# A change to a kernel

A Trainium2 kernel in Tile for eight cores. Each change is traced through the code before it is run; then its result is given, and at the end why.

## The inputs

From the reference program:

~~~python
kernel_name = 'mk_seq_preln_d1_jaxref_r8_d156d5'
~~~

The reference program's inputs, by name, type and shape, before any split over the cores:

~~~text
L0_attn_x: bfloat16 [8, 256, 128]
L0_attn_WQ: bfloat16 [1024, 128]
L0_attn_bQ: bfloat16 [1024]
L0_attn_WK: bfloat16 [1024, 128]
L0_attn_bK: bfloat16 [1024]
L0_attn_WV: bfloat16 [1024, 128]
L0_attn_bV: bfloat16 [1024]
L0_attn_WO: bfloat16 [128, 1024]
L0_attn_bO: bfloat16 [128]
L0_attn_Wg: bfloat16 [1024, 128]
L0_attn_bg: bfloat16 [1024]
L0_attn_alpha_logit: bfloat16 [16, 64]
L0_attn_ln_gamma: bfloat16 [128]
L0_attn_ln_beta: bfloat16 [128]
L0_ffn_W1: bfloat16 [8, 512, 128]
L0_ffn_W2: bfloat16 [8, 128, 512]
L0_ffn_Wr: bfloat16 [8, 128]
~~~

## The kernel

This version passes the check below.

~~~python
import concourse.bass as bass
from concourse import mybir
from concourse.masks import make_identity
BF = mybir.dt.bfloat16
F32 = mybir.dt.float32
I32 = mybir.dt.int32
AF = mybir.ActivationFunctionType
OP = mybir.AluOpType
CORES = ("core_a", "core_b", "hbm")
EPS = 1e-5
NT = 8
NG = 4
E, F = 8, 512
def input_shard_spec():
    return {"L0_attn_x": (CORES, None, None)}
def kernel(tc, ins, outs):
    nc = tc.nc
    with tc.sbuf_pool(name="sb", bufs=1) as sb, tc.psum_pool(name="ps", bufs=1) as ps:
        with tc.manual_schedule():
            body(tc, nc, ins, outs, sb, ps)
def body(tc, nc, ins, outs, sb, ps):
    V, S, G, P = nc.vector, nc.scalar, nc.gpsimd, nc.tensor
    out = outs[0]
    def tile(shape, dt, name):
        return sb.tile(shape, dt, name=name)
    def pproj(name, shape=(128, 2, 256), dt=F32):
        return ps.tile(list(shape), dt, name=name, tag="proj", bufs=4)
    x_sb = tile([128, 2, 128], BF, "x_sb")
    pk1 = tile([8, 128], BF, "pk1")
    pk2 = tile([2, 128], BF, "pk2")
    bias = tile([128, 1024], BF, "bias")
    bvo = tile([128, 1152], BF, "bvo")
    bvb = tile([128, 512], BF, "bvb")
    warm = tile([128, 512], BF, "warm")
    wr = tile([8, 128], BF, "wr")
    wT = {n: tile([128, 1, 1024], BF, n + "T") for n in ("WQ", "WK", "WV", "Wg")}
    woT = tile([128, 8, 128], BF, "woT")
    w1T = tile([128, 1, E * F], BF, "w1T")
    w2T = tile([128, 4, E * 128], BF, "w2T")
    def row(n):
        return ins[n].rearrange("(o c) -> o c", o=1)
    V.memset(bias[:].bitcast(F32), 0.0)
    V.memset(warm[:].bitcast(F32), 0.0)
    nc.sync.dma_start(out=x_sb[:], in_=ins["L0_attn_x"][0].rearrange("(j p) d -> p j d", p=128))
    nc.scalar.preload_act_table_set("natural_log_exp_and_others")
    nc.scalar.dma_start(out=pk1[:], in_=ins["L0_attn_alpha_logit"].rearrange("h i -> (h i)").rearrange("(n p) -> n p", p=128))
    S.copy(bvo[:].bitcast(F32).rearrange("p (a s) -> p a s", a=3), warm[:, 0:384].bitcast(F32).unsqueeze(1).to_broadcast([128, 3, 192]))
    nc.scalar.dma_start(out=pk2[0:1, :], in_=row("L0_attn_ln_gamma"))
    nc.scalar.dma_start(out=pk2[1:2, :], in_=row("L0_attn_ln_beta"))
    for n in ("WQ", "WK", "WV", "Wg"):
        nc.sync.dma_start_transpose(out=wT[n][:], in_=ins["L0_attn_" + n][:, :])
    nc.sync.dma_start(out=wr[:], in_=ins["L0_ffn_Wr"][:, :])
    nc.sync.dma_start(out=bvo[0:1, 1024:1152], in_=row("L0_attn_bO"))
    nc.sync.dma_start_transpose(out=woT[:], in_=ins["L0_attn_WO"][:, :])
    nc.sync.dma_start(out=bvb[:], in_=row("L0_attn_bV")[:, 0:512].to_broadcast([128, 512]))
    nc.sync.dma_start_transpose(out=w1T[:], in_=ins["L0_ffn_W1"].rearrange("e f d -> (e f) d"))
    nc.sync.dma_start_transpose(out=w2T[:], in_=ins["L0_ffn_W2"].rearrange("e d f -> (e d) f"))
    def causal(a, pattern):
        G.affine_select(out=a, in_=a, pattern=pattern, compare_op=OP.is_ge, fill=0.0, base=0, channel_multiplier=-1)
    def zero(eng, ap):
        eng.memset(ap.bitcast(F32), 0.0)
    KS = [tile([128, 4, 4, 2, 64], BF, f"KS{i}") for i in range(2)]
    KL = tile([128, NT, 2, 64], BF, "KL")
    vb = tile([128, 1], F32, "vb")
    V.memset(vb[:], EPS * EPS)
    mhalf = tile([128, 4], F32, "mhalf")
    V.memset(mhalf[:], -0.5)
    zero(V, KS[0][:].rearrange("p a j q s -> p (a j q s)"))
    ident = tile([128, 128], BF, "ident")
    make_identity(nc, ident[:])
    io8 = tile([128, 8], F32, "io8")
    for r, n in ((0, "bQ"), (64, "bK"), (32, "bg"), (96, "bg")):
        G.dma_start(out=bias[r:r + 1, :], in_=row("L0_attn_" + n))
    G.dma_start(out=bvo[0:1, 0:1024], in_=row("L0_attn_bV"))
    mask = tile([128, 128], BF, "mask")
    AA = tile([128, 3, 2, NT, 128], BF, "AA")
    def stile(name):
        return ps.tile([128, 512], F32, name=name, tag="S", bufs=4)
    wps = stile("wps")
    def keep_warm(n):
        for i in range(n):
            P.matmul(wps[:], warm[:, 0:128], warm[:], start=True, stop=True)
    keep_warm(3)
    def bmm(o, rows, i, k, start):
        P.matmul(o, bias[rows, k * 128:(k + 1) * 128], ident[rows, i:i + 1].to_broadcast([rows.stop - rows.start, 128]),
                 start=start, stop=False, skip_group_check=True)
    ROW = {"WQ": 0, "Wg": 32, "WK": 64}
    def biases(c, *names, g=None):
        jobs = [(n, ROW[n], c) for n in names] + ([("g", 96, g)] if g is not None else [])
        t = {n: pproj("p", (128, 4, 128)) for n, _, _ in jobs}
        for u in range(4):
            for n, i, cc in jobs:
                bmm(t[n][:, u, :], slice(0, 96) if len(jobs) == 1 else slice(i, i + 32), i, 4 * cc + u, u == 0)
        return t
    st = tile([128, 2, 6], F32, "st")
    mv = tile([128, 2, 2], F32, "mv")
    lnv = tile([128, 2], F32, "lnv")
    rr = tile([128, 2, 2], F32, "rr")
    nla = tile([128, 8], F32, "nla")
    xn = tile([128, 2, 128], BF, "xn")
    gbf = tile([128, 2], F32, "gbf")
    lgf = tile([128, 8], F32, "lgf")
    sq = tile([128, 7, 8], F32, "sq")
    r8 = tile([128, 8], F32, "r8")
    Ef = tile([128, NT, 74], F32, "Ef")
    V.memset(Ef[:, :, 8:9], 1.0)
    zero(V, AA[:, 0, 1, :, :])
    xnT = tile([128, 256], BF, "xnT")
    wrT = tile([128, 8], BF, "wrT")
    Et = tile([128, NT, 74], BF, "Et")
    Ft = tile([128, NT, 72], BF, "Ft")
    def square(i):
        V.tensor_tensor(out=sq[:, i], in0=sq[:, i - 1], in1=sq[:, i - 1], op=OP.mult)
    def widen(lo, n, by):
        V.tensor_tensor(out=Ef[:, :, lo:lo + n], in0=Ef[:, :, 8:8 + n], in1=by.unsqueeze(2).to_broadcast([128, NT, n]), op=OP.mult)
    def flip(lo, hi):
        G.tensor_copy(Ft[:, :, 65 - hi:65 - lo], Ef[:, :, lo + 8:hi + 8][:, :, ::-1])
    sc = tile([128, 2, 2], F32, "sc")
    v1 = tile([128, 2], F32, "v1")
    def rstd(j):
        S.activation(lnv[:, j:j + 1], mv[:, j, 1:2], AF.Ln, scale=1.0 + EPS, bias=vb[:])
        if j == 0:
            S.activation(nla[:], lgf[:], AF.Exp, scale=-1.0)
        S.activation(rr[:, 0, j:j + 1], lnv[:, j:j + 1], AF.Exp, scale=-0.5)
    def normal(j):
        V.tensor_scalar(out=xn[:, j, :], in0=x_sb[:, j, :], scalar1=mv[:, j, 0:1], scalar2=rr[:, 0, j:j + 1],
                        op0=OP.subtract, op1=OP.mult)
    def transposed(j):
        pT = pproj("pT", (128, 128), BF) if j else ps.tile([128, 128], BF, name="pT", tag="S", bufs=4)
        P.transpose(pT[:], xn[:, j, :], ident[:])
        c = slice(j * 128, (j + 1) * 128)
        if j:
            return lambda: S.activation(xnT[:, c], pT[:], AF.Identity, scale=gbf[:, 0:1], bias=gbf[:, 1:2])
        return lambda: V.tensor_scalar(out=xnT[:, c], in0=pT[:], scalar1=gbf[:, 0:1], scalar2=gbf[:, 1:2], op0=OP.mult, op1=OP.add)
    pk1T = pproj("pk1T", (128, 8), BF)
    P.transpose(pk1T[:], pk1[:], ident[0:8, 0:8])
    keep_warm(3)
    pk2T = pproj("pk2T", (128, 2), BF)
    P.transpose(pk2T[:], pk2[:], ident[0:2, 0:2])
    V.bn_stats(out=st[:, 0, :], in_=x_sb[:, 0, :])
    V.bn_stats(out=st[:, 1, :], in_=x_sb[:, 1, :])
    V.bn_aggr(out=mv[:, 0, :], in_=st[:, 0, :])
    V.tensor_scalar_max(lgf[:], pk1T[:], -9.7)
    V.bn_aggr(out=mv[:, 1, :], in_=st[:, 1, :])
    rstd(0)
    rstd(1)
    S.preload_act_table_set("silu_and_others")
    V.tensor_scalar(out=nla[:], in0=nla[:], scalar1=1.0, scalar2=None, op0=OP.add)
    V.reciprocal(sq[:, 0], nla[:])
    V.tensor_scalar(out=v1[:], in0=mv[:, :, 1], scalar1=EPS, scalar2=None, op0=OP.add)
    normal(0)
    affine0 = transposed(0)
    G.memset(mask[:], 1.0)
    causal(mask[:], [[1, 128]])
    b0 = biases(0, "WQ") | biases(0, "WK")
    square(1)
    V.tensor_copy(Ef[:, :, 9], sq[:, 0])
    V.tensor_copy(gbf[:], pk2T[:])
    square(2)
    widen(10, 2, sq[:, 1])
    square(3)
    affine0()
    V.reciprocal(r8[:], sq[:, 3])
    widen(12, 4, sq[:, 2])
    square(4)
    widen(0, 8, r8[:])
    widen(16, 8, sq[:, 3])
    square(5)
    V.tensor_copy(Et[:, :, 0:16], Ef[:, :, 0:16])
    widen(24, 16, sq[:, 4])
    G.tensor_tensor(out=rr[:, 1, :], in0=v1[:], in1=mhalf[:, 0:2], op=OP.pow)
    zero(G, KS[1][:].rearrange("p a j q s -> p (a j q s)"))
    flip(-7, 8)
    flip(8, 32)
    xl = tile([128, 2, 128], F32, "xl")
    Qr = tile([128, NT, 256], BF, "Qr")
    Kr = tile([128, NT, 256], BF, "Kr")
    Gt = tile([128, NT, 256], BF, "Gt")
    Vt = tile([128, 2, 1024], BF, "Vt")
    QA = tile([128, NT, 128], BF, "QA")
    KA = tile([128, NT, 128], BF, "KA")
    QD = tile([128, NT, 256], BF, "QD")
    QL = tile([128, NT, 2, 64], BF, "QL")
    OG = tile([128, NT, 256], BF, "OG")
    x1 = tile([128, 2, 128], F32, "x1")
    def residual():
        for j in range(2):
            G.tensor_scalar(out=xl[:, j, :], in0=x_sb[:, j, :], scalar1=sc[:, 0, j:j + 1], scalar2=sc[:, 1, j:j + 1],
                            op0=OP.mult, op1=OP.add)
    def tl(c):
        return slice(4 * c, 4 * c + 4)
    def tk(b):
        return slice(128 * b, 128 * b + 128)
    def copy(eng, dst, src):
        (S.copy if eng is S else V.tensor_copy)(dst, src)
    def wmm(o, n, k, b):
        P.matmul(o, wT[n][:, 0, k * 128:(k + 1) * 128], xnT[:, tk(b)], start=False, stop=True, skip_group_check=True)
    def project(n, b, c, t=None):
        t = (t or biases(c, n))[n]
        for u in range(4):
            wmm(t[:, u, :], n, 4 * c + u, b)
        return t
    def qproj(b, c, t=None):
        t = project("WQ", b, c, t)
        return lambda eng=S: copy(eng, Qr[:, tl(c), tk(b)], t[:])
    def kproj(b, c, t=None):
        t = project("WK", b, c, t)
        return lambda eng=S: copy(eng, Kr[:, tl(c), tk(b)], t[:])
    def gproj(b, c, t=None):
        t = project("Wg", b, c, t)
        return lambda: S.activation(Gt[:, tl(c), tk(b)], t[:], AF.Silu)
    def vproj(b, c):
        pv = stile("pv") if b else pproj("pv", (128, 512))
        o = slice(512 * c, 512 * c + 512)
        P.matmul(pv[:], ident[:, 0:1].to_broadcast([128, 128]), bvo[:, o], start=True, stop=False)
        P.matmul(pv[:], xnT[:, tk(b)], wT["WV"][:, 0, o], start=False, stop=True)
        return lambda eng=S: copy(eng, Vt[:, b, o], pv[:])
    def v10proj(pv):
        P.matmul(pv[:], xnT[:, tk(1)], wT["WV"][:, 0, 0:512], start=True, stop=True)
        S.copy(Vt[:, 1, 0:512], pv[:])
    def v10bias():
        V.tensor_tensor(out=Vt[:, 1, 0:512], in0=Vt[:, 1, 0:512], in1=bvb[:], op=OP.add)
    def tab(t, c, lo, n, blocks=None):
        v = t[:, tl(c), lo:lo + n]
        return v if blocks is None else v.unsqueeze(2).to_broadcast([128, 4, blocks, n])
    def decayD(b, c):
        a = tl(c)
        V.tensor_tensor(out=QD[:, a, tk(b)].rearrange("p a (b t) -> p a b t", t=16),
                        in0=Qr[:, a, tk(b)].rearrange("p a (b t) -> p a b t", t=16), in1=tab(Et, c, 0, 16, 8), op=OP.mult)
    def decayS(b, c, js=range(4)):
        a, i = tl(c), (2 * b + c) % 2
        k = Kr[:, a, tk(b)].rearrange("p a (h t) -> p a h t", h=2)
        for j in js:
            n = 16 * (j + 1)
            V.tensor_tensor(out=KS[i][:, :, j, :, 0:n], in0=k[:, :, :, 0:n], in1=tab(Ft, c, 56 - 16 * j, n, 2), op=OP.mult)
    def decayQL(eng, b, c):
        a = tl(c)
        eng.tensor_tensor(out=QL[:, a, b], in0=Qr[:, a, 128 * b + 64:128 * b + 128], in1=tab(Ef if eng is G else Et, c, 8, 64), op=OP.mult)
    def decayKL(eng, b, c):
        a = tl(c)
        eng.tensor_tensor(out=KL[:, a, b], in0=Kr[:, a, 128 * b:128 * b + 64], in1=tab(Ft, c, 0, 64), op=OP.mult)
    def decayK0(c):
        a = tl(c)
        G.tensor_tensor(out=KA[:, a, 64:128], in0=Kr[:, a, 64:128], in1=tab(Ft, c, 0, 64), op=OP.mult)
    def decayK1(c):
        a = tl(c)
        G.tensor_tensor(out=KA[:, a, 0:64], in0=KL[:, a, 0], in1=Et[:, a, 72:73].to_broadcast([128, 4, 64]), op=OP.mult)
    def decayQ0(eng, c):
        a = tl(c)
        eng.tensor_tensor(out=QA[:, a, 0:64], in0=Qr[:, a, 128:192], in1=tab(Et, c, 8, 64), op=OP.mult)
    def decayQ1(eng, c):
        a = tl(c)
        eng.tensor_tensor(out=QA[:, a, 64:128], in0=QL[:, a, 1], in1=Et[:, a, 72:73].to_broadcast([128, 4, 64]), op=OP.mult)
    def half(A, h):
        return A[h][:].rearrange("p (u t) -> p u t", u=4)
    def evac_act(A, i, c, h):
        S.copy(AA[:, i, h, tl(c), :], half(A, h))
    def evac_dve(A, i, c, h):
        V.copy_predicated(AA[:, i, h, tl(c), :], mask[:].bitcast(mybir.dt.uint16).unsqueeze(1).to_broadcast([128, 4, 128]), half(A, h))
    def diag(b, c, h):
        causal(AA[:, b, h, tl(c), :], [[0, 4], [1, 128]])
    def scores(b, c, warmup=0):
        A = [stile("A") for _ in range(2)]
        for _ in range(warmup):
            P.matmul(A[0][:], warm[:, 0:128], warm[:], start=True, stop=True, skip_group_check=True)
        i = (2 * b + c) % 2
        QDb = QD[:, :, tk(b)].rearrange("p a (q j t) -> p a j q t", q=2, j=4)
        for u in range(4):
            for j in range(4):
                for hh in range(2):
                    r = slice(64 * hh, 64 * hh + 64)
                    o = A[hh][:, u * 128:u * 128 + 128].rearrange("p (q j t) -> p j q t", q=2, j=4)
                    P.matmul(o[:, j], KS[i][r, u, j].rearrange("p q s -> p (q s)"), QDb[r, 4 * c + u, j], start=True, stop=True, skip_group_check=True)
        for u in range(4):
            for hh in range(2):
                r = slice(64 * hh, 64 * hh + 64)
                P.matmul(A[hh][0:64, u * 128 + 64:u * 128 + 128], KL[r, 4 * c + u, b, :], QL[r, 4 * c + u, b, :], start=True, stop=True, skip_group_check=True)
        return A
    def cross(c):
        A = [stile("X") if c else pproj("X", (128, 512)) for _ in range(2)]
        for u in range(4):
            for hh in range(2):
                r = slice(64 * hh, 64 * hh + 64)
                P.matmul(A[hh][:, u * 128:u * 128 + 128], KA[r, 4 * c + u, :], QA[r, 4 * c + u, :], start=True, stop=True, skip_group_check=True)
        return [lambda eng, h=h: copy(eng, AA[:, 2, h, tl(c), :], A[h][:].rearrange("p (u t) -> p u t", u=4)) for h in range(2)]
    def av(b, c):
        O = stile("O")[:].rearrange("p (u t) -> p u t", u=4)
        for u in range(4):
            p = 4 * c + u
            for s in range(b, -1, -1):
                for hh in range(2):
                    h = 2 * p + hh
                    P.matmul(O[64 * hh:64 * hh + 64, u, :], Vt[:, s, 64 * h:64 * h + 64], AA[:, 2 if s < b else b, hh, p, :],
                             start=s == b, stop=s == 0, skip_group_check=True)
        return lambda: V.tensor_tensor(out=OG[:, tl(c), tk(b)], in0=O, in1=Gt[:, tl(c), tk(b)], op=OP.mult)
    st2 = tile([128, 2, 6], F32, "st2")
    mv2 = tile([128, 2, 2], F32, "mv2")
    ve = tile([128, 2], F32, "ve")
    r2 = tile([128, 2], F32, "r2")
    xn2 = tile([128, 2, 128], BF, "xn2")
    x2T = tile([128, 256], BF, "x2T")
    lgt = tile([128, 2, 8], F32, "lgt")
    m8 = tile([128, 2, 8], F32, "m8")
    i8 = tile([128, 2, 8], mybir.dt.uint32, "i8")
    i8f = tile([128, 2, 8], F32, "i8f")
    w12 = tile([128, 2, 2], F32, "w12")
    dl = tile([128, 2], F32, "dl")
    gate = tile([128, 2, 8], F32, "gate")
    g2 = tile([128, 2, 8], F32, "g2")
    hT = tile([128, 2, E, 4, 128], BF, "hT")
    mine = tile([128, 2, 128], BF, "mine")
    xo = tile([128, 2, 128], F32, "xo")
    def wo(j):
        y = pproj("y", (128, 128))
        P.matmul(y[:], ident[:, 0:1].to_broadcast([128, 128]), bvo[:, 1024:1152], start=True, stop=False)
        for p in range(NT):
            P.matmul(y[:], OG[:, p, j * 128:(j + 1) * 128], woT[:, p, :], start=False, stop=p == NT - 1)
        def power():
            V.tensor_scalar(out=ve[:, j:j + 1], in0=mv2[:, j, 1:2], scalar1=EPS, scalar2=None, op0=OP.add)
            G.tensor_tensor(out=r2[:, j:j + 1], in0=ve[:, j:j + 1], in1=mhalf[:, 0:1], op=OP.pow)
        return (lambda: V.tensor_tensor(out=x1[:, j, :], in0=y[:], in1=xl[:, j, :], op=OP.add),
                lambda: V.bn_stats(out=st2[:, j, :], in_=x1[:, j, :]),
                lambda: V.bn_aggr(out=mv2[:, j, :], in_=st2[:, j, :]),
                power)
    def ln2(j):
        V.tensor_scalar(out=xn2[:, j, :], in0=x1[:, j, :], scalar1=mv2[:, j, 0:1], scalar2=r2[:, j:j + 1],
                        op0=OP.subtract, op1=OP.mult)
    def ln2t(j):
        pT = ps.tile([128, 128], BF, name="pT2", tag="S", bufs=4)
        P.transpose(pT[:], xn2[:, j, :], ident[:])
        V.tensor_copy(x2T[:, j * 128:(j + 1) * 128], pT[:])
    def router(j, between=(lambda: None, lambda: None)):
        pl = pproj("pl", (128, 8))
        P.matmul(pl[:], x2T[:, j * 128:(j + 1) * 128], wrT[:], start=True, stop=True)
        V.max(out=m8[:, j, :], in_=pl[:])
        between[0]()
        V.max_index(out=i8[:, j, :], in_max=m8[:, j, :], in_values=pl[:])
        V.tensor_tensor(out=dl[:, j:j + 1], in0=m8[:, j, 0:1], in1=m8[:, j, 1:2], op=OP.subtract)
        between[1]()
        V.tensor_copy(i8f[:, j, :], i8[:, j, :])
        S.activation(dl[:, j:j + 1], dl[:, j:j + 1], AF.Tanh, scale=0.5)
    def gates(j):
        V.tensor_scalar(out=w12[:, j, 1:2], in0=dl[:, j:j + 1], scalar1=-0.5, scalar2=0.5, op0=OP.mult, op1=OP.add)
        V.tensor_scalar(out=w12[:, j, 0:1], in0=dl[:, j:j + 1], scalar1=0.5, scalar2=0.5, op0=OP.mult, op1=OP.add)
        (V if j else G).tensor_scalar(out=g2[:, j, :], in0=io8[:], scalar1=i8f[:, j, 1:2], scalar2=w12[:, j, 1:2], op0=OP.is_equal, op1=OP.mult)
        V.tensor_scalar(out=gate[:, j, :], in0=io8[:], scalar1=i8f[:, j, 0:1], scalar2=w12[:, j, 0:1], op0=OP.is_equal, op1=OP.mult)
    def gates2(j):
        V.tensor_tensor(out=gate[:, j, :], in0=gate[:, j, :], in1=g2[:, j, :], op=OP.add)
    def f1(j, e):
        ph = stile("ph")
        for k in range(4):
            P.matmul(ph[:, k * 128:(k + 1) * 128], w1T[:, 0, e * F + k * 128:e * F + (k + 1) * 128], x2T[:, j * 128:(j + 1) * 128], start=True, stop=True)
        return lambda: S.activation(hT[:, j, e].rearrange("p k t -> p (k t)"), ph[:], AF.Silu)
    def f1s(j, *es):
        for e in es:
            f1(j, e)()
    pys = {}
    def f2(j, e):
        if e % 2 == 0 or j or e == 7:
            pys[j, e] = pproj("py", (128, 2, 128))
        else:
            pys[j, e] = pys[j, e - 1]
        for k in range(4):
            P.matmul(pys[j, e][:, e % 2, :], hT[:, j, e, k, :], w2T[:, k, e * 128:(e + 1) * 128], start=k == 0, stop=k == 3)
    def comb(j, e):
        g, acc, y = gate[:, j, e:e + 1], (xo if e in (3, 5) else x1)[:, j, :], pys[j, e][:, e % 2, :]
        if e == 1:
            V.tensor_scalar(out=xo[:, j, :], in0=y, scalar1=g, scalar2=None, op0=OP.mult)
        else:
            V.scalar_tensor_tensor(out=mine[:, j, :] if e == 7 else acc, in0=y, scalar=g, in1=acc, op0=OP.mult, op1=OP.add)
    def merge(j):
        V.tensor_tensor(out=x1[:, j, :], in0=x1[:, j, :], in1=xo[:, j, :], op=OP.add)
    def f2c(j, *es):
        for e in es:
            f2(j, e)
        for e in es:
            comb(j, e)
    every = tile([64, 2, 8, 2, 128], BF, "every")
    def exchange(j):
        with tc.collective(replica_groups=[list(range(8))], shared_outs=[every[:, j]], sems=1) as cc:
            (recv,) = cc.sems
            inc = cc.remote_dma_broadcast_einops(every[:, j], mine[:, j, :], remote_sem=recv, repeat="R (q s) f -> S q R s f", sizes={"s": 2})
            cc.wait_inc(recv, inc, acquire=[every[:, j]])
        nc.sync.dma_start(out=out[:, j * 128:(j + 1) * 128, :].rearrange("r (q s) d -> q r (s d)", s=2), in_=every[:, j].rearrange("q r s d -> q r (s d)"))
    def routerw():
        G.iota(io8[:], pattern=[[1, 8]], base=0, channel_multiplier=0, allow_small_or_imprecise_dtypes=True)
    def routerw2():
        wrp = ps.tile([128, 8], BF, name="wrp", tag="S", bufs=4)
        P.transpose(wrp[:], wr[:], ident[0:8, 0:8])
        V.tensor_copy(wrT[:], wrp[:])
    q00 = qproj(0, 0, b0)
    q00()
    k00 = kproj(0, 0, b0)
    k00()
    widen(40, 32, sq[:, 5])
    V.tensor_tensor(out=Ef[:, :, 72], in0=sq[:, 5], in1=sq[:, 5], op=OP.mult)
    flip(32, 65)
    q01 = qproj(0, 1)
    k01 = kproj(0, 1)
    decayD(0, 0)
    decayQL(G, 0, 0)
    decayKL(G, 0, 0)
    q01()
    k01()
    v00 = vproj(0, 0)
    v01 = vproj(0, 1)
    v00()
    decayS(0, 0)
    decayQL(G, 0, 1)
    decayKL(G, 0, 1)
    v01()
    a00 = scores(0, 0)
    normal(1)
    affine1 = transposed(1)
    decayD(0, 1)
    decayS(0, 1)
    evac_act(a00, 0, 0, 0)
    diag(0, 0, 0)
    evac_dve(a00, 0, 0, 1)
    V.tensor_scalar(out=sc[:, 0, :], in0=rr[:, 1, :], scalar1=1.0, scalar2=None, op0=OP.add)
    V.scalar_tensor_tensor(out=sc[:, 1, :], in0=mv[:, :, 0], scalar=-1.0, in1=rr[:, 1, :], op0=OP.mult, op1=OP.mult)
    residual()
    g00 = gproj(0, 0)
    affine1()
    g00()
    routerw2()
    V.tensor_copy(Et[:, :, 16:73], Ef[:, :, 16:73])
    a01 = scores(0, 1)
    evac_act(a01, 0, 1, 0)
    diag(0, 1, 0)
    evac_dve(a01, 0, 1, 1)
    t10 = biases(0, "WQ", "WK", "Wg", g=1)
    q10 = qproj(1, 0, t10)
    q10()
    k10 = kproj(1, 0, t10)
    k10()
    pv10 = stile("pv")
    o00 = av(0, 0)
    g10 = gproj(1, 0, t10)
    g10()
    g01 = gproj(0, 1, {"Wg": t10["g"]})
    g01()
    decayK0(0)
    decayK1(0)
    decayQ0(G, 0)
    decayD(1, 0)
    decayQL(V, 1, 0)
    decayKL(V, 1, 0)
    decayQ1(G, 0)
    decayS(1, 0)
    o00()
    o01 = av(0, 1)
    o01()
    v10proj(pv10)
    decayK0(1)
    decayK1(1)
    t11 = biases(1, "WQ", "WK", "Wg")
    q11 = qproj(1, 1, t11)
    q11()
    k11 = kproj(1, 1, t11)
    k11()
    a10 = scores(1, 0)
    evac_act(a10, 1, 0, 0)
    evac_act(a10, 1, 0, 1)
    c0 = cross(0)
    c0[0](S)
    decayQ0(G, 1)
    diag(1, 0, 0)
    diag(1, 0, 1)
    y0 = wo(0)
    c0[1](S)
    decayD(1, 1)
    decayQL(V, 1, 1)
    decayKL(V, 1, 1)
    decayS(1, 1)
    zero(G, AA[:, 1, 1, 4:8, :])
    decayQ1(V, 1)
    y0[0]()
    y0[1]()
    y0[2]()
    y0[3]()
    v10bias()
    routerw()
    v11 = vproj(1, 1)
    v11()
    a11 = scores(1, 1)
    evac_act(a11, 1, 1, 0)
    diag(1, 1, 0)
    evac_dve(a11, 1, 1, 1)
    c1 = cross(1)
    c1[0](S)
    g11 = gproj(1, 1, t11)
    ln2(0)
    c1[1](S)
    g11()
    o10 = av(1, 0)
    ln2t(0)
    o10()
    o11 = av(1, 1)
    o11()
    f1s(0, 0)
    router(0)
    f1s(0, 1)
    f1s(0, 2)
    y1 = wo(1)
    gates(0)
    y1[0]()
    gates2(0)
    y1[1]()
    f1s(0, 3)
    f2(0, 0)
    f2(0, 1)
    f1s(0, 4)
    f2(0, 2)
    y1[2]()
    y1[3]()
    comb(0, 0)
    comb(0, 1)
    f1s(0, 5)
    f2(0, 3)
    f1s(0, 6)
    f2(0, 4)
    ln2(1)
    comb(0, 2)
    ln2t(1)
    f1s(0, 7)
    f2(0, 5)
    comb(0, 3)
    comb(0, 4)
    f1s(1, 0)
    f2(0, 6)
    router(1, (lambda: comb(0, 5), lambda: comb(0, 6)))
    f1s(1, 1)
    merge(0)
    f2(0, 7)
    comb(0, 7)
    exchange(0)
    f1s(1, 2)
    f1s(1, 3)
    gates(1)
    gates2(1)
    f2(1, 0)
    f1s(1, 4)
    comb(1, 0)
    f2(1, 1)
    f1s(1, 5)
    comb(1, 1)
    f2(1, 2)
    f1s(1, 6)
    comb(1, 2)
    f2(1, 3)
    f1s(1, 7)
    comb(1, 3)
    f2(1, 4)
    f2(1, 5)
    comb(1, 4)
    comb(1, 5)
    f2(1, 6)
    comb(1, 6)
    merge(1)
    f2(1, 7)
    comb(1, 7)
    exchange(1)
~~~

## The check

Each version is built for the chip and then run in the instruction-level simulator with its race detector on. The run must end, and the outputs must be finite and agree with the reference within bounds. A version can fail by a data race, a semaphore race, a deadlock, NaN or inf, wrong values, a read of memory that it has not written, or a refusal by the build. The simulator fills memory that was never written with NaN and refuses most reads of bytes that still belong to an earlier tile. Tile gives a tile its slot at its first write; tiles of one tag take their slots in the order in which the code first writes them, while other ready work may be reordered; a deadlock over slots is found when the kernel is built.

## Change 1, to the kernel above

~~~diff
--- before.py
+++ after.py
@@ -61,10 +61,10 @@
         eng.memset(ap.bitcast(F32), 0.0)
     KS = [tile([128, 4, 4, 2, 64], BF, f"KS{i}") for i in range(2)]
     KL = tile([128, NT, 2, 64], BF, "KL")
+    mhalf = tile([128, 2], F32, "mhalf")
+    V.memset(mhalf[:], -0.5)
     vb = tile([128, 1], F32, "vb")
     V.memset(vb[:], EPS * EPS)
-    mhalf = tile([128, 4], F32, "mhalf")
-    V.memset(mhalf[:], -0.5)
     zero(V, KS[0][:].rearrange("p a j q s -> p (a j q s)"))
     ident = tile([128, 128], BF, "ident")
     make_identity(nc, ident[:])
@@ -116,7 +116,6 @@
     def flip(lo, hi):
         G.tensor_copy(Ft[:, :, 65 - hi:65 - lo], Ef[:, :, lo + 8:hi + 8][:, :, ::-1])
     sc = tile([128, 2, 2], F32, "sc")
-    v1 = tile([128, 2], F32, "v1")
     def rstd(j):
         S.activation(lnv[:, j:j + 1], mv[:, j, 1:2], AF.Ln, scale=1.0 + EPS, bias=vb[:])
         if j == 0:
@@ -147,7 +146,6 @@
     S.preload_act_table_set("silu_and_others")
     V.tensor_scalar(out=nla[:], in0=nla[:], scalar1=1.0, scalar2=None, op0=OP.add)
     V.reciprocal(sq[:, 0], nla[:])
-    V.tensor_scalar(out=v1[:], in0=mv[:, :, 1], scalar1=EPS, scalar2=None, op0=OP.add)
     normal(0)
     affine0 = transposed(0)
     G.memset(mask[:], 1.0)
@@ -168,7 +166,7 @@
     square(5)
     V.tensor_copy(Et[:, :, 0:16], Ef[:, :, 0:16])
     widen(24, 16, sq[:, 4])
-    G.tensor_tensor(out=rr[:, 1, :], in0=v1[:], in1=mhalf[:, 0:2], op=OP.pow)
+    G.scalar_tensor_tensor(out=rr[:, 1, :], in0=mv[:, :, 1], scalar=EPS, in1=mhalf[:], op0=OP.add, op1=OP.pow)
     zero(G, KS[1][:].rearrange("p a j q s -> p (a j q s)"))
     flip(-7, 8)
     flip(8, 32)
@@ -295,7 +293,6 @@
         return lambda: V.tensor_tensor(out=OG[:, tl(c), tk(b)], in0=O, in1=Gt[:, tl(c), tk(b)], op=OP.mult)
     st2 = tile([128, 2, 6], F32, "st2")
     mv2 = tile([128, 2, 2], F32, "mv2")
-    ve = tile([128, 2], F32, "ve")
     r2 = tile([128, 2], F32, "r2")
     xn2 = tile([128, 2, 128], BF, "xn2")
     x2T = tile([128, 256], BF, "x2T")
@@ -316,8 +313,7 @@
         for p in range(NT):
             P.matmul(y[:], OG[:, p, j * 128:(j + 1) * 128], woT[:, p, :], start=False, stop=p == NT - 1)
         def power():
-            V.tensor_scalar(out=ve[:, j:j + 1], in0=mv2[:, j, 1:2], scalar1=EPS, scalar2=None, op0=OP.add)
-            G.tensor_tensor(out=r2[:, j:j + 1], in0=ve[:, j:j + 1], in1=mhalf[:, 0:1], op=OP.pow)
+            G.scalar_tensor_tensor(out=r2[:, j:j + 1], in0=mv2[:, j, 1:2], scalar=EPS, in1=mhalf[:, 0:1], op0=OP.add, op1=OP.pow)
         return (lambda: V.tensor_tensor(out=x1[:, j, :], in0=y[:], in1=xl[:, j, :], op=OP.add),
                 lambda: V.bn_stats(out=st2[:, j, :], in_=x1[:, j, :]),
                 lambda: V.bn_aggr(out=mv2[:, j, :], in_=st2[:, j, :]),
@@ -467,8 +463,8 @@
     decayQ0(G, 1)
     diag(1, 0, 0)
     diag(1, 0, 1)
+    v11 = vproj(1, 1)
     y0 = wo(0)
-    c0[1](S)
     decayD(1, 1)
     decayQL(V, 1, 1)
     decayKL(V, 1, 1)
@@ -478,11 +474,11 @@
     y0[0]()
     y0[1]()
     y0[2]()
+    routerw()
     y0[3]()
     v10bias()
-    routerw()
-    v11 = vproj(1, 1)
     v11()
+    c0[1](S)
     a11 = scores(1, 1)
     evac_act(a11, 1, 1, 0)
     diag(1, 1, 0)
~~~

### Trace

1. Hunks in diff order.
 - `mhalf` shrinks from [128,4] to [128,2] and its memset moves ahead of `vb`.
 - Tile `v1` [128,2] goes.
 - Its V add goes.
 - `rr[:, 1, :]` is now made by one G `scalar_tensor_tensor` (add, pow).
 - Tile `ve` goes.
 - `power()` becomes one G `scalar_tensor_tensor` into `r2[:, j:j+1]`.
 - `v11 = vproj(1, 1)` moves before `wo(0)` (PE, tag S).
 - `c0[1](S)` moves after `v11()` (ACT, tag proj).
 - `routerw()` moves before `y0[3]()` (G, `io8`).

2. `mhalf`: does any read pass column 1? The remaining reads are `in1=mhalf[:]` and `in1=mhalf[:, 0:1]`. `V.memset(mhalf[:], -0.5)` fills both columns before either read. SBUF only shrinks.

3. First fused op: shapes. `mv[:, :, 1]` is [128,2] with step 2, `mhalf[:]` is [128,2], and `rr[:, 1, :]` is [128,2]. All are fp32 in SBUF at partition 0, so the bar on GpSimd touching PSUM is not met. The value is (var + 1e-5)^-0.5, which the removed pair also formed. Its producers are the two `V.bn_aggr` into `mv`, both earlier in the code, so a V-to-G dependency through `mv` replaces the one through `v1`. The consumers, the two `sc` ops on V, stay later. `rstd` writes `rr[:, 0, ...]`, which is disjoint.

4. Is that instruction legal on GpSimd? The old code already ran `op=OP.pow` on G in `tensor_tensor`, and two-op `tensor_scalar` on G. Whether G accepts the three-operand form with pow second is not printed, and the Trainium skill does not say; it only notes that two-input elementwise work there is slower. This stays a residual risk rather than a shown fault.

5. `power()`: j=0 reads `mv2[:, 0, 1:2]`, written by `y0[2]`, called before `y0[3]`. j=1 has `y1[2]()` then `y1[3]()`. `r2` is read in `ln2(j)` later. No remaining line names `ve` or `v1`.

6. S tag, four slots, by first write: wps 0, pT 1, a00 2 and 3, wrp 0, a01 1 and 2, O of o00 3, O of o01 0, pv10 1 (named early, written in `v10proj`), a10 2 and 3. Next is v11's pv at 0, then a11 at 1 and 2, c1's X at 3 and 0, and O of o10 at 1. `cross(0)` and `wo(0)` use proj, so this sequence equals the old one.

7. Can the earlier v11 matmul block PE in a cycle? Slot 0 needs `o01()` on V, whose inputs are av(0,1) on PE and `g01()` on ACT, all before it. Its operands `xnT[:, tk(1)]`, `wT["WV"]` and `bvo` were made earlier. a11 at slot 1 needs the pv10 copy, and slot 2 needs `evac_act(a10, 1, 0, 0)`. X at slot 3 needs `evac_act(a10, 1, 0, 1)`, and slot 0 needs `v11()`. Each release precedes its waiter in code order, so no back edge forms.

8. proj tag: t10 holds 0 to 3. t11 WQ, WK, Wg take 0, 1, 2; X of cross(0) take 3 and 0; y0 takes 1. Live together at the worst: Wg, X, X, y0, which is four. Does y0 wait on the delayed `c0[1]`? No: slot 1 is released by `k11()`, earlier on ACT. The next three, pl, y1 and the first py, take the slots released by `c0[0]`, `y0[0]()` and `c0[1]`, long since issued.

9. ACT order is now c0[0], v11 copy, c0[1], a11 evacuation. `c0[1]` writes `AA[:, 2, 1, 0:4, :]`, read first in `av(1, 0)`, later. The v11 copy writes `Vt[:, 1, 512:1024]`; `v10bias` touches columns 0:512 only. PSUM banks: pv and X are separate tiles in separate banks, so ACT and PE or V do not meet in one bank without a tile dependency.

10. `wo(0)` after v11 reads `OG[:, p, 0:128]` from o00 and o01, both traced earlier. PE issue order changes; no operand does.

11. `routerw` before the pow on G: iota writes `io8` only; its first readers are in `gates(0)`. The `zero(G, AA[:, 1, 1, 4:8, :])` still precedes `evac_dve(a11, 1, 1, 1)`, whose predicated copy needs those zeros.

12. Weighing: slots, reads and order all close. The riskiest new access is G reading `mv` directly for pow. Its data is closed by the `bn_aggr` lines; its legality on the engine is the one point no line settles. A pass is forecast, with a build refusal as the main alternative.

Verdict before the run: it passes the check (chance of passing: 66 in 100).

### Result

The version was refused by the build.

~~~text
ValueError: I-228: Engine Pool is invalid for TensorScalarPtr instruction. Must be DVE. A scalar_tensor_tensor runs only on the Vector engine (DVE), and the compiler refuses the program. Use nc.vector.scalar_tensor_tensor
~~~

## Trying a fix

The message refuses a `TensorScalarPtr` instruction on Pool, the engine behind `nc.gpsimd` and so `G`: a `scalar_tensor_tensor` runs only on DVE. The change writes two such lines, one into `rr[:, 1, :]` and one in `power()` into `r2[:, j:j + 1]`; the message does not say which it met, and both break the rule. Step 4 named this legality as a risk but left it open. The other `scalar_tensor_tensor` calls, in `comb` and for `sc`, are on `V`. To keep both operations on `G`, the repair must add `EPS` and raise to -0.5 in forms that Pool takes. The kernel already runs `tensor_scalar` and `tensor_tensor` with `OP.pow` on `G`, so these two in place keep the work off `V` and need neither `v1` nor `ve`. Moving the pow to `V` would put it on an engine where the kernel never ran it.

~~~diff
--- before.py
+++ after.py
@@ -167,5 +167,6 @@
     V.tensor_copy(Et[:, :, 0:16], Ef[:, :, 0:16])
     widen(24, 16, sq[:, 4])
-    G.scalar_tensor_tensor(out=rr[:, 1, :], in0=mv[:, :, 1], scalar=EPS, in1=mhalf[:], op0=OP.add, op1=OP.pow)
+    G.tensor_scalar(out=rr[:, 1, :], in0=mv[:, :, 1], scalar1=EPS, scalar2=None, op0=OP.add)
+    G.tensor_tensor(out=rr[:, 1, :], in0=rr[:, 1, :], in1=mhalf[:], op=OP.pow)
     zero(G, KS[1][:].rearrange("p a j q s -> p (a j q s)"))
     flip(-7, 8)
@@ -314,5 +315,6 @@
             P.matmul(y[:], OG[:, p, j * 128:(j + 1) * 128], woT[:, p, :], start=False, stop=p == NT - 1)
         def power():
-            G.scalar_tensor_tensor(out=r2[:, j:j + 1], in0=mv2[:, j, 1:2], scalar=EPS, in1=mhalf[:, 0:1], op0=OP.add, op1=OP.pow)
+            G.tensor_scalar(out=r2[:, j:j + 1], in0=mv2[:, j, 1:2], scalar1=EPS, scalar2=None, op0=OP.add)
+            G.tensor_tensor(out=r2[:, j:j + 1], in0=r2[:, j:j + 1], in1=mhalf[:, 0:1], op=OP.pow)
         return (lambda: V.tensor_tensor(out=x1[:, j, :], in0=y[:], in1=xl[:, j, :], op=OP.add),
                 lambda: V.bn_stats(out=st2[:, j, :], in_=x1[:, j, :]),
~~~

No `scalar_tensor_tensor` remains on `G`, and both replacement forms appear on `G` in the kernel that passed, though there `tensor_scalar` carried two operations. Each pow reads the element it overwrites, on the same partitions, and Tile orders it after the add. The values match the former V-then-G pair. The refusal hid the moved `v11` and `c0[1](S)`, whose slots and releases close on a recount. A pass is likely. Chance of passing: 88 in 100.

The patched version passed the check.

The patched version passed, so the build accepts the one-operation `tensor_scalar` and the in-place pow on `G`. It was not run on a chip. The patch removes both refused instructions, and the only order it adds is that each pow follows its own add. It gives up the fused instruction, but `v1` and `ve` stay removed and no add returns to `V`. The shrunk `mhalf` and the moved `v11`, `c0[1](S)` and `routerw()` passed together; none was tested alone.

## Why change 1 failed

The deciding rule comes from the build's message: the engine alone decides, and shapes, dtypes and the scalar value play no part. Of the two calls, the `rr` instruction is likely the one reported, since it is traced first. Before the change these lines were safe because add and pow were separate: the add was a `tensor_scalar` on `V`, and Pool received only a `tensor_tensor`.

On a chip. The build refuses this version, so no program exists and nothing reaches a chip.

The trace in hindsight. Step 4 met the cause and let it go: "Whether G accepts the three-operand form with pow second is not printed". It treated `op=OP.pow` in `tensor_tensor` and two-op `tensor_scalar` on G as near evidence, though neither is a `scalar_tensor_tensor`. It also tied the doubt to pow being second, while the engine restriction covers the whole instruction.

The printed kernel held a hint. Its `scalar_tensor_tensor` calls are all on `V`, and the old code split add and pow into two instructions at both places. That suggests the rule but does not prove it. Step 5 checked only names and order in `power()` and skipped the engine question for the second call.

Step 8's slot numbers for proj are relative. Counted from `pk1T`, t10 takes 2, 3, 0, 1, and the numbers of t11, X and y0 shift by two; the release argument for them is unchanged, and the patched version built without a slot deadlock. The S count in step 6 recounts correctly.

To carry over. When a change writes a `scalar_tensor_tensor` or moves one to another engine, check that the call is on the Vector engine. Legal `tensor_tensor` and `tensor_scalar` calls on Pool do not show that Pool accepts the fused instruction.
